# Double-buffering the load of the scatter tables' partial sums in the last layer's mean stage (SG, sums_in, and the sync and vector loops around them)

A Trainium2 kernel in raw Bass, reviewed for correctness before it was run.

## The reference

~~~python
import numpy as np
import jax
import jax.numpy as jnp
def _softmax(x, axis=-1):
    return jax.nn.softmax(x, axis=axis)
def _gelu(x):
    return jax.nn.gelu(x, approximate=True)
def _silu(x):
    return jax.nn.silu(x)
def _sigmoid(x):
    return jax.nn.sigmoid(x)
def _layernorm(x, axis=-1, eps=1e-05):
    m = jnp.mean(x, axis=axis, keepdims=True)
    v = jnp.var(x, axis=axis, keepdims=True)
    return (x - m) / jnp.sqrt(v + eps)
def _scatter_add(tgt, idx, src, axis=0):
    return tgt.at[idx].add(src)
def _segment_sum(src, seg, n):
    return jax.ops.segment_sum(src, seg, n)
kernel_name = 'mk_gnn_resnorm_d4_gnn_r8_c6932c'
def setup_inputs(seed: int=0):
    np.random.seed(seed)
    _w = jnp.asarray
    def _rec_inputs():
        import jax
        import jax.numpy as jnp
        _gk = jax.random.key(seed)
        x = -0.000202 + 1 * jax.random.normal(jax.random.fold_in(_gk, 1), (6250, 128), jnp.float32)
        _s = jax.random.randint(jax.random.fold_in(_gk, 2), (50000,), 0, 6250, jnp.int32)
        _d = jax.random.randint(jax.random.fold_in(_gk, 3), (50000,), 0, 6250, jnp.int32)
        _loop = jnp.arange(6250, dtype=jnp.int32)
        src = jnp.concatenate([_s, _d, _loop])
        dst = jnp.concatenate([_d, _s, _loop])
        _o = jnp.argsort(dst, stable=True)
        src = src[_o]
        dst = dst[_o]
        edge_attr_128 = -8.513e-05 + 0.999844 * jax.random.normal(jax.random.fold_in(_gk, 12), (106250, 128), jnp.float32)
        edge_weight = jax.random.uniform(jax.random.fold_in(_gk, 14), (106250,), jnp.float32, 0.0, 0.999999)
        return (x, src, dst, edge_attr_128, edge_weight)
    x, src, dst, edge_attr_128, edge_weight = _rec_inputs()
    def _L0_gnn_setup():
        import jax, jax.numpy as jnp
        import numpy as np
        N_NODES = 6250
        N_EDGES = 100000
        D_IN = 128
        D_OUT = 128
        key = jax.random.key(seed)
        ks = jax.random.split(key, 6)
        x = jax.random.normal(ks[0], (N_NODES, D_IN), dtype=jnp.float32)
        edge_src = jax.random.randint(ks[1], (N_EDGES,), 0, N_NODES)
        edge_dst = jax.random.randint(ks[2], (N_EDGES,), 0, N_NODES)
        edge_val = jax.random.uniform(ks[3], (N_EDGES,), dtype=jnp.float32)
        W = jax.random.normal(ks[4], (D_OUT, D_IN), dtype=jnp.float32) / np.sqrt(D_IN)
        b = jax.random.normal(ks[5], (D_OUT,), dtype=jnp.float32) * 0.01
        return {'x': x, 'edge_src': edge_src, 'edge_dst': edge_dst, 'edge_val': edge_val, 'W': W, 'b': b}
    _L0_gnn_all = _L0_gnn_setup()
    _L0_gnn_in = {k: v for k, v in _L0_gnn_all.items() if k in ('W', 'b')}
    del _L0_gnn_all
    def _L1_gnn_setup():
        import jax, jax.numpy as jnp
        import numpy as np
        N = 12500
        E = 200000
        D_IN = 128
        D_HID = 128
        def gcn_conv(x, src, dst, norm, W, b, n_nodes):
            h = x @ W
            msg = h[src] * norm[:, None]
            out = jax.ops.segment_sum(msg, dst, num_segments=n_nodes)
            return out + b
        def _prep_edges(edge_index, n_nodes):
            loops = jnp.arange(n_nodes, dtype=edge_index.dtype)
            src = jnp.concatenate([edge_index[0], loops])
            dst = jnp.concatenate([edge_index[1], loops])
            deg = jax.ops.segment_sum(jnp.ones_like(dst, dtype=jnp.float32), dst, num_segments=n_nodes)
            dinv = jnp.where(deg > 0, jax.lax.rsqrt(deg), 0.0)
            norm = dinv[src] * dinv[dst]
            return (src, dst, norm)
        key = jax.random.key(seed)
        k1, k2, k3, k4 = jax.random.split(key, 4)
        x = jax.random.normal(k1, (N, D_IN), dtype=jnp.float32)
        edge_index = jax.random.randint(k2, (2, E), 0, N, dtype=jnp.int64)
        s1 = 1.0 / np.sqrt(D_IN)
        s2 = 1.0 / np.sqrt(D_HID)
        W1 = jax.random.uniform(k3, (D_IN, D_HID), jnp.float32, -s1, s1)
        W2 = jax.random.uniform(k4, (D_HID, D_HID), jnp.float32, -s2, s2)
        b1 = jnp.zeros((D_HID,), jnp.float32)
        b2 = jnp.zeros((D_HID,), jnp.float32)
        return {'x': x, 'edge_index': edge_index, 'W1': W1, 'b1': b1, 'W2': W2, 'b2': b2}
    _L1_gnn_all = _L1_gnn_setup()
    _L1_gnn_in = {k: v for k, v in _L1_gnn_all.items() if k in ('W1', 'b1', 'W2', 'b2')}
    del _L1_gnn_all
    def _L2_gnn_setup():
        import jax, jax.numpy as jnp
        import numpy as np
        N_NODES = 2500
        N_EDGES = 80000
        D = 128
        EPS = 1e-05
        def _layernorm(x, g, b):
            mu = jnp.mean(x, axis=-1, keepdims=True)
            var = jnp.var(x, axis=-1, keepdims=True)
            return (x - mu) * jax.lax.rsqrt(var + EPS) * g + b
        key = jax.random.key(seed)
        ks = jax.random.split(key, 16)
        s = lambda fan_in: 1.0 / np.sqrt(fan_in)
        inp = {'h_V': jax.random.normal(ks[0], (N_NODES, D), jnp.float32), 'h_E': jax.random.normal(ks[1], (N_EDGES, D), jnp.float32), 'edge_idx': jax.random.randint(ks[2], (2, N_EDGES), 0, N_NODES, jnp.int64), 'W1': jax.random.uniform(ks[3], (3 * D, D), jnp.float32, -s(3 * D), s(3 * D)), 'b1': jnp.zeros((D,), jnp.float32), 'W2': jax.random.uniform(ks[4], (D, D), jnp.float32, -s(D), s(D)), 'b2': jnp.zeros((D,), jnp.float32), 'W3': jax.random.uniform(ks[5], (D, D), jnp.float32, -s(D), s(D)), 'b3': jnp.zeros((D,), jnp.float32), 'Wd1': jax.random.uniform(ks[6], (D, 4 * D), jnp.float32, -s(D), s(D)), 'bd1': jnp.zeros((4 * D,), jnp.float32), 'Wd2': jax.random.uniform(ks[7], (4 * D, D), jnp.float32, -s(4 * D), s(4 * D)), 'bd2': jnp.zeros((D,), jnp.float32), 'g1': jnp.ones((D,), jnp.float32), 'beta1': jnp.zeros((D,), jnp.float32), 'g2': jnp.ones((D,), jnp.float32), 'beta2': jnp.zeros((D,), jnp.float32)}
        return inp
    _L2_gnn_all = _L2_gnn_setup()
    _L2_gnn_in = {k: v for k, v in _L2_gnn_all.items() if k in ('W1', 'b1', 'W2', 'b2', 'W3', 'b3', 'Wd1', 'bd1', 'Wd2', 'bd2', 'g1', 'beta1', 'g2', 'beta2')}
    del _L2_gnn_all
    def _L3_gnn_setup():
        import jax, jax.numpy as jnp
        import numpy as np
        N = 6250
        D = 128
        E = 100000
        key = jax.random.key(seed)
        k1, k2, k3, k4 = jax.random.split(key, 4)
        x = jax.random.normal(k1, (N, D), dtype=jnp.float32)
        W = jax.random.normal(k2, (2 * D, D), dtype=jnp.float32) * (1.0 / np.sqrt(D))
        edge_src = jax.random.randint(k3, (E,), 0, N, dtype=jnp.int32)
        edge_dst = jax.random.randint(k4, (E,), 0, N, dtype=jnp.int32)
        edge_val = jnp.ones((E,), dtype=jnp.float32)
        return {'x': x, 'W': W, 'edge_src': edge_src, 'edge_dst': edge_dst, 'edge_val': edge_val}
    _L3_gnn_all = _L3_gnn_setup()
    _L3_gnn_in = {k: v for k, v in _L3_gnn_all.items() if k in ('W',)}
    del _L3_gnn_all
    return {'x': x, 'src': src, 'dst': dst, 'edge_attr_128': edge_attr_128, 'edge_weight': edge_weight, 'L0_gnn_W': _L0_gnn_in['W'], 'L0_gnn_b': _L0_gnn_in['b'], 'L1_gnn_W1': _L1_gnn_in['W1'], 'L1_gnn_b1': _L1_gnn_in['b1'], 'L1_gnn_W2': _L1_gnn_in['W2'], 'L1_gnn_b2': _L1_gnn_in['b2'], 'L2_gnn_W1': _L2_gnn_in['W1'], 'L2_gnn_b1': _L2_gnn_in['b1'], 'L2_gnn_W2': _L2_gnn_in['W2'], 'L2_gnn_b2': _L2_gnn_in['b2'], 'L2_gnn_W3': _L2_gnn_in['W3'], 'L2_gnn_b3': _L2_gnn_in['b3'], 'L2_gnn_Wd1': _L2_gnn_in['Wd1'], 'L2_gnn_bd1': _L2_gnn_in['bd1'], 'L2_gnn_Wd2': _L2_gnn_in['Wd2'], 'L2_gnn_bd2': _L2_gnn_in['bd2'], 'L2_gnn_g1': _L2_gnn_in['g1'], 'L2_gnn_beta1': _L2_gnn_in['beta1'], 'L2_gnn_g2': _L2_gnn_in['g2'], 'L2_gnn_beta2': _L2_gnn_in['beta2'], 'L3_gnn_W': _L3_gnn_in['W']}
def reference(x, src, dst, edge_attr_128, edge_weight, L0_gnn_W, L0_gnn_b, L1_gnn_W1, L1_gnn_b1, L1_gnn_W2, L1_gnn_b2, L2_gnn_W1, L2_gnn_b1, L2_gnn_W2, L2_gnn_b2, L2_gnn_W3, L2_gnn_b3, L2_gnn_Wd1, L2_gnn_bd1, L2_gnn_Wd2, L2_gnn_bd2, L2_gnn_g1, L2_gnn_beta1, L2_gnn_g2, L2_gnn_beta2, L3_gnn_W):
    import jax
    import jax.numpy as jnp
    def _L0_gnn_ref(x, edge_src, edge_dst, edge_val, W, b):
        import jax, jax.numpy as jnp
        import numpy as np
        N_NODES = 6250
        N_EDGES = 100000
        D_IN = 128
        D_OUT = 128
        msgs = edge_val[:, None] * x[edge_src]
        h = jax.ops.segment_sum(msgs, edge_dst, num_segments=N_NODES)
        out = jnp.einsum('nd,od->no', h, W) + b
        return jax.nn.relu(out)
    def _L1_gnn_ref(x, edge_index, W1, b1, W2, b2):
        import jax, jax.numpy as jnp
        import numpy as np
        N = 12500
        E = 200000
        D_IN = 128
        D_HID = 128
        def gcn_conv(x, src, dst, norm, W, b, n_nodes):
            h = x @ W
            msg = h[src] * norm[:, None]
            out = jax.ops.segment_sum(msg, dst, num_segments=n_nodes)
            return out + b
        def _prep_edges(edge_index, n_nodes):
            loops = jnp.arange(n_nodes, dtype=edge_index.dtype)
            src = jnp.concatenate([edge_index[0], loops])
            dst = jnp.concatenate([edge_index[1], loops])
            deg = jax.ops.segment_sum(jnp.ones_like(dst, dtype=jnp.float32), dst, num_segments=n_nodes)
            dinv = jnp.where(deg > 0, jax.lax.rsqrt(deg), 0.0)
            norm = dinv[src] * dinv[dst]
            return (src, dst, norm)
        n_nodes = x.shape[0]
        src, dst, norm = _prep_edges(edge_index, n_nodes)
        h = gcn_conv(x, src, dst, norm, W1, b1, n_nodes)
        h = jax.nn.relu(h)
        out = gcn_conv(h, src, dst, norm, W2, b2, n_nodes)
        return out
    def _L2_gnn_ref(h_V, h_E, edge_idx, W1, b1, W2, b2, W3, b3, Wd1, bd1, Wd2, bd2, g1, beta1, g2, beta2):
        import jax, jax.numpy as jnp
        import numpy as np
        N_NODES = 2500
        N_EDGES = 80000
        D = 128
        EPS = 1e-05
        def _layernorm(x, g, b):
            mu = jnp.mean(x, axis=-1, keepdims=True)
            var = jnp.var(x, axis=-1, keepdims=True)
            return (x - mu) * jax.lax.rsqrt(var + EPS) * g + b
        src_idx, tgt_idx = (edge_idx[0], edge_idx[1])
        n = h_V.shape[0]
        h_EV = jnp.concatenate([h_E, h_V[src_idx], h_V[tgt_idx]], axis=-1)
        h = jax.nn.relu(h_EV @ W1 + b1)
        h = jax.nn.relu(h @ W2 + b2)
        h_message = h @ W3 + b3
        msg_sum = jax.ops.segment_sum(h_message, tgt_idx, num_segments=n)
        cnt = jax.ops.segment_sum(jnp.ones((h_message.shape[0],), h_message.dtype), tgt_idx, num_segments=n)
        dh = msg_sum / cnt[:, None]
        h_V = _layernorm(h_V + dh, g1, beta1)
        dh = jax.nn.relu(h_V @ Wd1 + bd1) @ Wd2 + bd2
        h_V = _layernorm(h_V + dh, g2, beta2)
        return h_V
    def _L3_gnn_ref(x, W, edge_src, edge_dst, edge_val):
        import jax, jax.numpy as jnp
        import numpy as np
        N = 6250
        D = 128
        E = 100000
        n = x.shape[0]
        msgs = edge_val[:, None] * x[edge_dst]
        h1 = jax.ops.segment_sum(msgs, edge_src, num_segments=n)
        degree = jax.ops.segment_sum(edge_val, edge_src, num_segments=n)
        h1 = h1 / (degree[:, None] + 1e-06)
        h = jnp.concatenate([x, h1], axis=1)
        return h @ W
    edge_index = jnp.stack([src, dst])
    x = _layernorm(x + _L0_gnn_ref(x, src, dst, edge_weight, L0_gnn_W, L0_gnn_b), axis=-1)
    x = _layernorm(x + _L1_gnn_ref(x, edge_index, L1_gnn_W1, L1_gnn_b1, L1_gnn_W2, L1_gnn_b2), axis=-1)
    x = _layernorm(x + _L2_gnn_ref(x, edge_attr_128, edge_index, L2_gnn_W1, L2_gnn_b1, L2_gnn_W2, L2_gnn_b2, L2_gnn_W3, L2_gnn_b3, L2_gnn_Wd1, L2_gnn_bd1, L2_gnn_Wd2, L2_gnn_bd2, L2_gnn_g1, L2_gnn_beta1, L2_gnn_g2, L2_gnn_beta2), axis=-1)
    x = _layernorm(x + _L3_gnn_ref(x, L3_gnn_W, src, dst, edge_weight), axis=-1)
    return x
_drawn_inputs = setup_inputs
def setup_inputs(seed=0):
    import zlib
    import numpy as np
    out = dict(_drawn_inputs(seed))
    spreads = {'L1_gnn_b1': (0.0, 0.1),
     'L1_gnn_b2': (0.0, 0.1),
     'L2_gnn_b1': (0.0, 0.8),
     'L2_gnn_b2': (0.0, 0.487),
     'L2_gnn_b3': (0.0, 0.1),
     'L2_gnn_bd1': (0.0, 0.387),
     'L2_gnn_bd2': (0.0, 0.1),
     'L2_gnn_g1': (1.0, 0.2),
     'L2_gnn_beta1': (0.0, 0.1),
     'L2_gnn_g2': (1.0, 0.2),
     'L2_gnn_beta2': (0.0, 0.1)}
    factors = {'edge_attr_128': 8.0, 'L0_gnn_b': 8.0, 'L2_gnn_W1': 2.884}
    for name, (base, spread) in spreads.items():
        noise = np.random.default_rng([zlib.crc32(name.encode()), seed]).standard_normal(out[name].shape)
        drawn = base * np.exp(spread * noise) if base else spread * noise
        out[name] = jnp.asarray(drawn.astype(out[name].dtype))
    for name, factor in factors.items():
        out[name] = (out[name] * factor).astype(out[name].dtype)
    return out
~~~

## The kernel before

This version passed the check below.

Parts that the change does not touch are left out, as marked.

~~~python
import concourse.bass as bass
from concourse import mybir
from contextlib import ExitStack
P = 128
N_NODES = 6250
N_EDGES = 106250
BLOCKS = -(-N_NODES // P)
NODES = BLOCKS * P
GROUP = 7
GROUPS = BLOCKS // GROUP
SPAN = GROUP * P
HALF = 8
BATCH = 4
ITERATIONS = -(-N_EDGES // (P * HALF * 2))
CHUNKS = ITERATIONS * HALF * 2
EDGES = CHUNKS * P
CHUNKS_AHEAD = CHUNKS + 2 * HALF
STEPS = CHUNKS // BATCH
WIDE = NODES + P
ROW = P + 1
EPS = 1e-5
TABLES = BATCH
ZERO_PARTS = 10
ZERO_COLS = WIDE * ROW // P // ZERO_PARTS
def gnn_program(nc, x, edge_attr_t, first_dst, dst_t, src_t, weight_t, w0_t, w1, w2, e_w1, e_w2, e_w3,
                e_wd1, e_wd2, w_last, row_vectors, e_b1, e_b2, e_bd1, out):
    f32, bf16, i32, u32 = mybir.dt.float32, mybir.dt.bfloat16, mybir.dt.int32, mybir.dt.uint32
    ALU = mybir.AluOpType
    ACT = mybir.ActivationFunctionType
    AX = mybir.AxisListType
    ds = bass.ds
    with ExitStack() as ctx:
        def sb(name, shape, dt=f32):
            return ctx.enter_context(nc.sbuf_tensor(name, shape, dt))
        def sem(name):
            return ctx.enter_context(nc.semaphore(name))
        def dram(name, shape, dt=f32):
            return nc.dram_tensor(name, shape, dt, kind="Internal").ap()
# ... lines 39 to 44 left out
        count_row_d = dram("count_row_d", [NODES])
        sums_d = [dram(f"sums{t}", [WIDE, ROW]) for t in range(TABLES)]
        X = sb("X", [P, BLOCKS, P])
        acc = sb("acc", [P, WIDE])
# ... lines 49 to 59 left out
        EW2 = sb("EW2", [P, P])
        EW3 = sb("EW3", [P, P])
        EWd1 = sb("EWd1", [P, 4 * P])
        EWd2 = sb("EWd2", [P, 4, P])
        WL = sb("WL", [P, 2, P])
        vec = sb("vec", [P, 10, P])
        eb2 = sb("eb2", [P, 1])
        minus_b2 = sb("minus_b2", [P, P])
        eb1 = sb("eb1", [P, 1])
        ebd1 = sb("ebd1", [P, 4])
        iota = sb("iota", [P, P])
        iopI = sb("iopI", [P, 1], i32)
        iop = sb("iop", [P, 1])
        trash = sb("trash", [P, 1])
        ident = sb("ident", [P, P])
        lower = sb("lower", [P, P])
        ones = sb("ones", [P, P])
        pick_dst = sb("pick_dst", [3, P], bf16)
        pick_src = sb("pick_src", [3, P], bf16)
        zeros = sb("zeros", [P, ZERO_COLS])
        count_row = sb("count_row", [1, WIDE])
        count = sb("count", [P, BLOCKS])
        dinv = sb("dinv", [P, BLOCKS])
        cinv = sb("cinv", [P, BLOCKS])
        space = sb("space", [P, 8 * HALF * P])
        def in_space(at, *shape):
            n = shape[0] * shape[1]
            return space[:, at:at + n].rearrange("p (a b) -> p a b", b=shape[1])
        G, Gw, O, Win = ([in_space((2 * n + b) * HALF * P, HALF, P) for b in range(2)] for n in range(4))
        turned_rows = [space[:, (6 * HALF * P + n * SPAN // 2):(6 * HALF * P + (n + 1) * SPAN // 2)].bitcast(bf16)
                       .rearrange("p (a b) -> p a b", b=P) for n in range(3)]
        PQ = in_space(0, GROUP, 2 * P)
        HD = in_space(0, 4, SPAN)
        SG = in_space(0, TABLES, GROUP * ROW)
        S1 = acc[:, 0:GROUP * ROW]
        IX = [sb(f"IX{b}", [P, HALF], i32) for b in range(2)]
        rows3 = [sb(f"rows3{b}", [3, HALF * P], bf16) for b in range(2)]
        OT = [sb(f"OT{b}", [P, BATCH, P]) for b in range(2)]
        ET = [sb(f"ET{b}", [P, BATCH, P]) for b in range(2)]
        H1 = [sb(f"H1{b}", [P, BATCH, P]) for b in range(2)]
        H2 = [sb(f"H2{b}", [P, BATCH, P]) for b in range(2)]
        eq = H2[0]
        iotaI = H2[1][:, 0, :].bitcast(i32)
        Mw = [sb(f"Mw{b}", [P, BATCH, ROW]) for b in range(2)]
        R = [sb(f"R{b}", [P, BATCH, ROW]) for b in range(2)]
        RX = [sb(f"RX{b}", [P, BATCH], i32) for b in range(2)]
        stage = sb("stage", [P, SPAN])
        firstF = stage[0:1, 0:CHUNKS]
        A = sb("A", [P, GROUP, P])
        V = sb("V", [P, GROUP, P])
        T = sb("T", [P, GROUP, P])
        TX = sb("TX", [P, GROUP, P])
        XT = sb("XT", [P, SPAN])
        HT = V[:].rearrange("p a b -> p (a b)")
        repeats = HT[:, 0:CHUNKS]
        low_bits, high_bits = XT[:, 0:CHUNKS], HT[:, 0:CHUNKS]
        dstF = TX[:].rearrange("p a b -> p (a b)")[:, 0:CHUNKS]
        stats = [sb(f"stats{n}", [P, GROUP, 6]) for n in range(2)]
        mv = [sb(f"mv{n}", [P, GROUP, 2]) for n in range(2)]
        var = [sb(f"var{n}", [P, GROUP]) for n in range(2)]
        rstd = [sb(f"rstd{n}", [P, GROUP]) for n in range(2)]
        minus_mean = sb("minus_mean", [P, GROUP])
        shift = sb("shift", [P, GROUP])
        rstd_dinv = sb("rstd_dinv", [P, GROUP])
        degree = sb("degree", [P, GROUP])
        per_degree = sb("per_degree", [P, GROUP])
        minus_half = sb("minus_half", [P, BLOCKS])
        B = sb("B", [P, GROUP, P])
        ps = ctx.enter_context(nc.psum_tensor("ps", [P, 8, 512], f32))
        N_LOADS = 17 + 10
# ... lines 130 to 165 left out
        acc_set = [sem(f"acc_set{s}") for s in range(5)]
        pq_product = sem("pq_product")
        pq_ready = sem("pq_ready")
        pq_stored = sem("pq_stored")
        pad_stored = sem("pad_stored")
        e_loaded = [sem(f"e_loaded{b}") for b in range(2)]
        q_loaded = [sem(f"q_loaded{b}") for b in range(2)]
        e_positions = sem("e_positions")
        ot_made = sem("ot_made")
        o_made = sem("o_made")
        h1_product = sem("h1_product")
        h1_ready = sem("h1_ready")
        h2_product = sem("h2_product")
        h2_ready = sem("h2_ready")
        e_summed = sem("e_summed")
        e_added = sem("e_added")
        hid_product = sem("hid_product")
        hid_ready = sem("hid_ready")
        ffn_product = sem("ffn_product")
        ffn_read = sem("ffn_read")
        v_ready = sem("v_ready")
        tx_ready = sem("tx_ready")
        l_rows = [sem(f"l_rows{b}") for b in range(2)]
        l_win = [sem(f"l_win{b}") for b in range(2)]
        l_bc = sem("l_bc")
        l_ot = sem("l_ot")
        l_eq = sem("l_eq")
        m_product = sem("m_product")
        m_ready = sem("m_ready")
        r_product = sem("r_product")
        r_ready = sem("r_ready")
        scattered = [sem(f"scattered{j}") for j in range(TABLES)]
        r_free = sem("r_free")
        sums_in = sem("sums_in")
        sums_used = sem("sums_used")
        out_stored = sem("out_stored")
        block = ctx.enter_context(nc.Block())
        def bank(n, k=1):
            return ps[:, n:n + k, :].rearrange("p a b -> p (a b)")
        def blocks_of(ap, width=P, n=GROUP):
            return ap[:, 0:n * width].rearrange("p (a b) -> p a b", b=width)
        def along(ap, n=P):
            return ap.unsqueeze(2).broadcast_to([ap.shape[0], ap.shape[1], n])
        def over(ap, n):
            return ap.unsqueeze(1).broadcast_to([ap.shape[0], n, ap.shape[1]])
        def acc_group(g):
            return acc[:, ds(g * SPAN, SPAN)]
        def x_group(g):
            return X[:, ds(g * GROUP, GROUP), :]
        def window_starts(eng, kind, c, n):
            _, starts = nc.values_load_multi_w_load_instructions(
                first[0:1, ds(c, n)], engines=[kind], min_val=0, max_val=NODES - 1,
                skip_runtime_bounds_check_because="destinations are node numbers")
            return list(starts)
        class Steps:
            def __init__(self, eng):
                self.eng, self.base, self.k, self.i, self.per = eng, 0, 0, None, 0
            def __call__(self, ins):
                self.go(ins)
                self.wait(0)
            def go(self, ins):
                ins.then_inc(dve_step, 1)
                self.k += 1
            def wait(self, back):
                n = self.base + self.k - back
                self.eng.wait_ge(dve_step, n if self.i is None else self.i * self.per + n)
            def enter(self, i, per, start=0):
                self.base += self.k - start * per
                self.i, self.per, self.k = i, per, 0
                self.start = start
            def leave(self, end):
                assert self.k == self.per, (self.k, self.per)
                self.base += end * self.per
                self.i, self.k = None, 0
        @block.sync
        def _(sp):
            SP = mybir.EngineType.SP
# ... lines 243 to 270 left out
            def store_groups(s, table, ready):
                rows = table[0:NODES, :].rearrange("(b p) d -> p b d", p=P)
                with sp.Fori(0, GROUPS) as g:
                    sp.wait_ge(ready, g + 1)
                    sp.dma_start(rows[:, ds(g * GROUP, GROUP), :], T[:]).then_inc(t_stored[s], 16)
            store_groups(0, table1, t_ready[0])
            store_groups(1, table2, t_ready[1])
            def load_rows3(b, c, done):
                sp.dma_start(rows3[b][:], edge_rows3[:, ds(c, HALF), :].rearrange("r c e -> r (c e)")
                             ).then_inc(done, 16)
            sp.wait_ge(rows_out, 96)
# ... lines 282 to 289 left out
            with sp.Fori(0, GROUPS) as g:
                sp.wait_ge(pq_ready, g + 1)
                sp.dma_start(rows_p[:, ds(g * GROUP, GROUP), :], PQ[:, :, 0:P]).then_inc(pq_stored, 16)
                sp.dma_start(rows_q[:, ds(g * GROUP, GROUP), :], PQ[:, :, P:2 * P]).then_inc(pq_stored, 16)
            sp.wait_ge(pq_stored, 32 * GROUPS)
            sp.wait_ge(pad_stored, 32)
            def load_edges(i, b):
                c = i * 2 * HALF + b * HALF
                if not (type(i) is int and i == 0):
                    sp.wait_ge(h1_product, i * 4 + (2 * b - 2))
                sp.sem_inc(gate["sp"], 1)
                sp.dma_start(Gw[b].rearrange("p a b -> p (a b)"), edge_attr_t[:, ds(c * P, HALF * P)]
                             ).then_inc(e_loaded[b], 16)
                load_rows3(b, c, e_loaded[b])
                for j, n0 in enumerate(window_starts(sp, SP, c, HALF)):
                    sp.dma_start(Win[b][:, j, :], table_q[ds(n0, P), :]).then_inc(q_loaded[b], 16)
            for b in range(2):
                load_edges(0, b)
            with sp.Fori(1, ITERATIONS) as i:
                for b in range(2):
                    load_edges(i, b)
            store_groups(3, table_x, t_ready[3])
            sp.wait_ge(t_stored[3], 16 * GROUPS)
            def load_last(i, b):
                c = i * 2 * HALF + b * HALF
                if not (type(i) is int and i == 0):
                    sp.wait_ge(l_bc, i * 4 + (2 * b - 2))
                load_rows3(b, c, l_rows[b])
                if not (type(i) is int and i == 0):
                    sp.wait_ge(m_product, i * 4 + (2 * b - 2))
                sp.sem_inc(gate["sp"], 1)
                for j, n0 in enumerate(window_starts(sp, SP, c, HALF)):
                    sp.dma_start(Win[b][:, j, :], table_x[ds(n0, P), :]).then_inc(l_win[b], 16)
            for b in range(2):
                load_last(0, b)
            with sp.Fori(1, ITERATIONS) as i:
                for b in range(2):
                    load_last(i, b)
            for j in range(TABLES):
                sp.wait_ge(scattered[j], 16 * STEPS)
            def load_sums(g):
                sp.wait_ge(sums_used, g)
                for t in range(TABLES):
                    rows = sums_d[t][0:NODES, :].rearrange("(b p) d -> p b d", p=P)
                    sp.dma_start(SG[:, t, :].rearrange("p (a b) -> p a b", b=ROW),
                                 rows[:, ds(g * GROUP, GROUP), :]).then_inc(sums_in, 16)
            load_sums(0)
            with sp.Fori(1, GROUPS) as g:
                load_sums(g)
            sp.wait_ge(out_stored, 16 * GROUPS)
        @block.gpsimd
        def _(pool):
            nc.gpsimd.iota(iotaI, pattern=[[1, P]], base=0, channel_multiplier=0).then_inc(made_iota, 1)
            nc.gpsimd.iota(iopI[:], pattern=[[0, 1]], base=0, channel_multiplier=1).then_inc(made_iota, 1)
            nc.gpsimd.memset(zeros[:], 0.0).then_inc(made_iota, 1)
            nc.gpsimd.memset(acc[:], 0.0).then_inc(made_iota, 1)
            nc.gpsimd.memset(count_row[:], 0.0).then_inc(made_iota, 1)
            nc.gpsimd.memset(minus_half[:], -0.5).then_inc(made_iota, 1)
            nc.gpsimd.memset(srcI[:, CHUNKS:CHUNKS_AHEAD], 0).then_inc(made_iota, 1)
            pool.wait_ge(made_iota, 7)
            pool.wait_ge(loaded, 16 * N_LOADS)
            def gather_half(k, table, used, i, b):
                pool.wait_ge(idx_ready[k][b], i + 1)
                if used is not None:
                    pool.wait_ge(used[b], i)
                elif not (type(i) is int and i == 0):
                    pool.wait_ge(h1_product, i * 4 + (2 * b - 2))
                pool.sem_inc(gate["pool"], 1)
                for j in range(HALF):
                    pool.indirect_dma_start(
                        G[b][:, j, :], None, table,
                        bass.IndirectOffsetOnAxis(ap=IX[b][:, j:j + 1].bitcast(u32), axis=0),
                    ).then_inc(gathered[k][b], 16)
            def gathers(k, table, used):
                for b in range(2):
                    gather_half(k, table, used, 0, b)
                with pool.Fori(1, ITERATIONS) as i:
                    for b in range(2):
                        gather_half(k, table, used, i, b)
            def rsqrt(s, n, z):
                pool.wait_ge(var_ready[s], n + 1)
                nc.gpsimd.tensor_tensor(rstd[z][:], var[z][:], minus_half[:, 0:GROUP], ALU.pow).then_inc(root_ready[s], 1)
# ... lines 372 to 401 left out
            shifts(4, 2 * GROUPS - 1, GROUPS - 1, 1)
            pool.wait_ge(zeroed, 16 * TABLES * ZERO_PARTS)
            with pool.Fori(0, ITERATIONS * 2) as i:
                for q in range(2):
                    t = i * 2 + q
                    pool.wait_ge(r_ready, t + 1)
                    for j in range(BATCH):
                        pool.wait_ge(scattered[j], t * 16)
                        pool.sem_inc(gate["pool"], 1)
                        pool.indirect_dma_start(
                            sums_d[j],
                            bass.IndirectOffsetOnAxis(ap=RX[q][:, j:j + 1].bitcast(u32), axis=0),
                            R[q][:, j, :], None, compute_op=ALU.add,
                        ).then_inc(scattered[j], 16)
                    pool.sem_inc(r_free, 1)
# ... lines 417 to 420 left out
        def _(act):
            act.wait_ge(made_iota, 7)
            act.wait_ge(loaded, 16 * N_LOADS)
            def indices(k, b, i):
                nc.scalar.copy(IX[b][:], srcI[:, ds(i * 2 * HALF + b * HALF, HALF)]).then_inc(idx_ready[k][b], 1)
            def indices_ahead(k):
                for b in range(2):
# ... lines 428 to 435 left out
            with act.Fori(0, ITERATIONS) as i:
                for b in range(2):
# ... lines 438 to 442 left out
                    for j in range(HALF):
                        last = nc.scalar.activation(Gw[b][:, j, :], G[b][:, j, :], ACT.Copy,
                                                    scale=wt[:, ds(i * 2 * HALF + b * HALF + j, 1)])
                    last.then_inc(scaled[b], 1)
            def set_acc(s, g):
# ... lines 448 to 460 left out
            def end_of_layer(g):
                if not (type(g) is int and g < 1):
                    act.wait_ge(t_stored[3], g * 16)
                    act.wait_ge(x_kept[3], g)
# ... lines 465 to 480 left out
            set_acc(0, GROUPS - 1)
            for t in range(TABLES):
                parts = sums_d[t].rearrange("n d -> (n d)").rearrange("(a p f) -> a p f", p=P, f=ZERO_COLS)
                for a in range(ZERO_PARTS):
# ... lines 485 to 509 left out
            def relu_h1(t, par):
                act.wait_ge(h1_product, t + 1)
                if not (type(t) is int and t < 2):
                    act.wait_ge(h2_product, t - 1)
                nc.scalar.activation(H1[par][:].rearrange("p a b -> p (a b)"), bank(2 + par), ACT.Relu,
# ... lines 515 to 553 left out
            def weigh(i, q, b, t, par):
# ... lines 555 to 559 left out
                for j in range(BATCH):
                    nc.scalar.activation(Mw[par][:, j, 0:P], bank(2 + par)[:, j * P:(j + 1) * P], ACT.Copy,
                                         scale=wt[:, ds(c + j, 1)])
                nc.scalar.copy(Mw[par][:, :, P:ROW], wt[:, ds(c, BATCH)].unsqueeze(2)).then_inc(m_ready, 1)
            def evacuate_r(i, q, b, t, par):
                act.wait_ge(r_product, t + 1)
# ... lines 566 to 600 left out
        def _(dve):
            DVE = mybir.EngineType.DVE
# ... lines 603 to 646 left out
            def sums(k):
# ... lines 648 to 650 left out
                with dve.Fori(0, ITERATIONS) as i:
                    step.enter(i, per)
                    for b in range(2):
                        c = i * 2 * HALF + b * HALF
                        dve.wait_ge(summed[k][b], i + 1)
                        starts = window_starts(dve, DVE, c, HALF)
                        def add(j):
                            step.go(nc.vector.tensor_tensor(acc[:, ds(starts[j], P)], acc[:, ds(starts[j], P)],
                                                            bank(2 * b, 2)[:, j * P:(j + 1) * P], ALU.add))
# ... lines 660 to 663 left out
                        for j in range(HALF):
# ... lines 665 to 678 left out
                            if k == 0:
                                step.wait(1)
                                add_count(j)
                            step.wait(1 if k == 0 or (k == 2 and j < 5) else 0)
                            if k == 2 and j in (0, 3):
                                dve.sem_inc(eq_made[j // 3], 1)
# ... lines 685 to 689 left out
            def statistics(s, source, z=0, minus=False):
# ... lines 691 to 697 left out
                if minus:
                    nc.vector.tensor_scalar(minus_mean[:], mv[z][:, :, 0], -1.0, None, ALU.mult)
                nc.vector.tensor_scalar(var[z][:], mv[z][:, :, 1], EPS, None, ALU.add).then_inc(var_ready[s], 1)
            def root_of(s, g):
                dve.wait_ge(root_ready[s], g + 1)
# ... lines 703 to 709 left out
            def scaled_by(to, source, by, g, row):
                for j in range(GROUP):
                    last = nc.vector.scalar_tensor_tensor(to[:, j, :], source[:, j, :],
                                                          by[:, ds(g * GROUP + j, 1)], vec[:, row, :],
                                                          ALU.mult, ALU.add)
                return last
            D = blocks_of(bank(0, 2))
# ... lines 717 to 722 left out
            def group0(g, start):
                dve.wait_ge(t_ready[0], g)
                dve.wait_ge(product[0], g + 1)
                nc.vector.scalar_tensor_tensor(A[:], D, 0.0, x_group(g), ALU.max, ALU.add
                                               ).then_inc(product_read[0], 1)
                dve.wait_ge(product_read[0], g + 1)
# ... lines 729 to 731 left out
                if start:
                    dve.wait_ge(count_in, 16)
                    nc.vector.tensor_scalar(dinv[:], count[:], 1.0, None, ALU.add).then_inc(deg_made, 1)
                    nc.vector.reciprocal(cinv[:], count[:])
                    dve.wait_ge(root_made, 1)
                step(nc.vector.tensor_tensor(rstd_dinv[:], rstd[0][:], dinv[:, ds(g * GROUP, GROUP)], ALU.mult))
                wait_t_free(0, g)
                dve.sem_inc(gate["dve"], 1)
                normalise(T[:], A[:], 0, rstd_dinv).then_inc(t_ready[0], 1)
            group0(0, True)
            with dve.Fori(1, GROUPS) as g:
                step.enter(g, 3, 1)
                group0(g, False)
                step.leave(GROUPS)
            dve.wait_ge(acc_set[0], GROUPS)
            sums(1)
            with dve.Fori(0, GROUPS) as g:
# ... lines 749 to 752 left out
                wait_t_free(1, g)
                nc.vector.scalar_tensor_tensor(T[:], A[:], 0.0, along(dinv[:, ds(g * GROUP, GROUP)]),
                                               ALU.max, ALU.mult).then_inc(t_ready[1], 1)
            dve.wait_ge(acc_set[1], GROUPS)
            sums(2)
            step(nc.vector.tensor_scalar(repeats, repeats, 1.0, None, ALU.min))
            step(nc.vector.tensor_scalar(dstF, srcF[:], -1.0, trash[:, 0:1], ALU.mult, ALU.add))
            step(nc.vector.tensor_tensor(dstF, dstF, repeats, ALU.mult))
            nc.vector.tensor_tensor(rowI[:], dstF, srcF[:], ALU.add).then_inc(row_index, 1)
            with dve.Fori(0, GROUPS) as g:
                step.enter(g, 3)
                dve.wait_ge(t_ready[2], g)
                dve.wait_ge(product[2], g + 1)
                scaled_by(A[:], D, dinv, g, VB2).then_inc(product_read[2], 1)
                dve.wait_ge(product_read[2], g + 1)
                step(nc.vector.tensor_tensor(A[:], A[:], x_group(g), ALU.add))
                statistics(2, A[:])
                root_of(2, g)
# ... lines 771 to 773 left out
                normalise(T[:], A[:]).then_inc(t_ready[2], 1)
                step.leave(GROUPS)
            dve.wait_ge(acc_clear, 1)
            def spread(t, par):
                dve.wait_ge(e_positions, t + 1)
                if not (type(t) is int and t < 2):
                    dve.wait_ge(h1_product, t - 1)
                nc.vector.tensor_scalar(OT[par][:].rearrange("p a b -> p (a b)"), bank(par), iop[:, 0:1], None,
                                        ALU.is_equal).then_inc(ot_made, 1)
            def edge_onehot(i, b, t):
                if not (type(t) is int and t < 4):
                    dve.wait_ge(e_summed, t - 2)
                nc.vector.tensor_tensor(O[b][:], over(iota[:], HALF),
                                        along(dloc[:, ds(i * 2 * HALF + b * HALF, HALF)]),
                                        ALU.is_equal).then_inc(o_made, 1)
            def max_h2(t, par):
                dve.wait_ge(h2_product, t + 1)
                if not (type(t) is int and t < 2):
                    dve.wait_ge(e_summed, t - 1)
                nc.vector.tensor_tensor(H2[par][:], blocks_of(bank(4), P, BATCH), over(minus_b2[:], BATCH),
                                        ALU.max).then_inc(h2_ready, 1)
            def edge_adds(i, s, t):
                dve.wait_ge(e_summed, t + 1)
                starts = window_starts(dve, DVE, i * 2 * HALF + s * BATCH, BATCH)
                for j, n0 in enumerate(starts):
                    step.wait(0)
                    step.go(nc.vector.tensor_tensor(acc[:, ds(n0, P)], acc[:, ds(n0, P)],
                                                    bank(5 + s % 2)[:, j * P:(j + 1) * P], ALU.add))
                    yield
                step.wait(0)
                dve.sem_inc(e_added, 1)
            def edge_iteration(i, start, end):
                for s in range(4):
# ... lines 807 to 813 left out
                    next(adds, None)
                    if not (end and s == 3):
                        spread(t + 1, (s + 1) % 2)
                    next(adds, None)
                    if s % 2 == 0:
                        edge_onehot(i, s // 2, t)
                        next(adds, None)
                    if not (start and s == 0):
                        max_h2(t - 1, (s + 1) % 2)
                    for _ in adds:
# ... lines 824 to 826 left out
            with dve.Fori(1, ITERATIONS - 1) as i:
                step.enter(i, 4 * BATCH, 1)
                edge_iteration(i, False, False)
                step.leave(ITERATIONS - 1)
            edge_iteration(ITERATIONS - 1, False, True)
            max_h2(STEPS - 1, 1)
# ... lines 833 to 835 left out
            MLP = blocks_of(bank(6, 2))
            def before_mlp(g):
                dve.wait_ge(product[3], g + 1)
                scaled_by(A[:], D, cinv, g, VB3).then_inc(product_read[3], 1)
                dve.wait_ge(product_read[3], g + 1)
                step(nc.vector.tensor_tensor(A[:], A[:], x_group(g), ALU.add))
                statistics(3, A[:])
            def mlp_input(g):
# ... lines 844 to 847 left out
                dve.wait_ge(turned[3], g)
                nc.vector.tensor_tensor(V[:], A[:], over(vec[:, VBE1, :], GROUP), ALU.add).then_inc(v_ready, 1)
                dve.wait_ge(v_ready, g + 1)
            def behind_mlp(g):
                dve.wait_ge(ffn_product, g + 1)
                if not (type(g) is int and g < 1):
                    dve.wait_ge(t_ready[3], g)
                statistics(4, MLP, 1)
            def layer_end(g):
                dve.wait_ge(root_ready[4], g * 2 + 1)
                dve.sem_inc(gate["dve"], 1)
                normalise(B[:], MLP, 1).then_inc(ffn_read, 1)
                dve.wait_ge(ffn_read, g + 1)
                step(nc.vector.tensor_tensor(B[:], B[:], over(vec[:, VG2, :], GROUP), ALU.mult))
                step(nc.vector.tensor_tensor(B[:], B[:], over(vec[:, VBE2, :], GROUP), ALU.add))
                step(nc.vector.tensor_tensor(B[:], B[:], x_group(g), ALU.add))
                statistics(4, B[:], 1, True)
            before_mlp(0)
            mlp_input(0)
            with dve.Fori(0, GROUPS - 1) as g:
                step.enter(g, 3 + 2 + 2 + 5)
                before_mlp(g + 1)
                mlp_input(g + 1)
                behind_mlp(g)
                layer_end(g)
                step.leave(GROUPS - 1)
            behind_mlp(GROUPS - 1)
            layer_end(GROUPS - 1)
            def last_spread(i, s, t, par):
                dve.wait_ge(l_bc, t + 1)
                if not (type(t) is int and t < 2):
                    dve.wait_ge(m_product, t - 1)
                nc.vector.tensor_scalar(OT[par][:].rearrange("p a b -> p (a b)"), bank(6 * par), iop[:, 0:1], None,
                                        ALU.is_equal).then_inc(l_ot, 1)
                if not (type(t) is int and t < 2):
                    dve.wait_ge(r_product, t - 1)
                nc.vector.tensor_tensor(ET[par][:], blocks_of(bank(6 * par + 1), P, BATCH),
                                        along(srcF[:, ds(i * 2 * HALF + s * BATCH, BATCH)]), ALU.is_equal
                                        ).then_inc(l_eq, 1)
            for s in range(4):
                last_spread(0, s, s, s % 2)
            with dve.Fori(1, ITERATIONS) as i:
                for s in range(4):
                    last_spread(i, s, i * 4 + s, s % 2)
            def mean_rows(g):
                dve.wait_ge(sums_in, g * (16 * TABLES) + 16 * TABLES)
                nc.vector.tensor_reduce(S1, SG.rearrange("p t n -> p n t"), axis=AX.X, op=ALU.add
                                        ).then_inc(sums_used, 1)
                dve.wait_ge(sums_used, g + 1)
                S1v = S1.rearrange("p (a b) -> p a b", b=ROW)
                step(nc.vector.tensor_scalar(degree[:], S1v[:, :, P], 1e-6, None, ALU.add))
                step(nc.vector.reciprocal(per_degree[:], degree[:]))
                dve.wait_ge(turned[4], g)
                dve.sem_inc(gate["dve"], 1)
                nc.vector.tensor_copy(T[:], x_group(g))
                nc.vector.tensor_tensor(TX[:], S1v[:, :, 0:P], along(per_degree[:]), ALU.mult).then_inc(tx_ready, 1)
                dve.wait_ge(tx_ready, g + 1)
            def result(g):
                dve.wait_ge(product[4], g + 1)
                dve.wait_ge(out_stored, g * 16)
                nc.vector.tensor_tensor(A[:], D, x_group(g), ALU.add).then_inc(product_read[4], 1)
                dve.wait_ge(product_read[4], g + 1)
                statistics(5, A[:], 0, True)
            mean_rows(0)
            with dve.Fori(0, GROUPS - 1) as g:
                step.enter(g, 2 + 2)
                mean_rows(g + 1)
                result(g)
                step.leave(GROUPS - 1)
            result(GROUPS - 1)
        @block.tensor
        def _(pe):
            mm = nc.tensor.matmul
            pe.wait_ge(setup_dloc, 1)
            half_c = CHUNKS // 2
            for z in range(2):
                last = mm(bank(z)[:, 0:half_c], ones[0:1, :], firstF[0:1, z * half_c:(z + 1) * half_c],
                          start=True, stop=True)
            last.then_inc(setup_bc, 1)
            pe.wait_ge(setup_dloc, 2)
            mm(bank(1)[:, 0:P], T[:, 0, :], EW3[:], start=True, stop=True)
            for a in range(-(-CHUNKS // P)):
                n = min(P, CHUNKS - a * P)
                for source, at in ((dloc[:], 2), (low_bits, 4), (high_bits, 6)):
                    last = nc.tensor.transpose(bank(at, 2)[0:n, a * P:(a + 1) * P], source[:, a * P:a * P + n],
                                               ident[:])
            last.then_inc(setup_tr, 1)
            pe.wait_ge(setup_ev, 6)
            def sums(k):
                with pe.Fori(0, ITERATIONS) as i:
                    for b in range(2):
                        if k == 2:
                            pe.wait_ge(srow_in[b], i * 16 + 16)
                            for q in range(2):
                                pe.wait_ge(eq_made[q], i * 2 + b)
                                mm(bank(4 + q), pick_src[:], rows3[b][:, q * 512:(q + 1) * 512],
                                   start=True, stop=True).then_inc(src_bc, 1)
                        rows = Gw[b] if k == 0 else G[b]
                        pe.wait_ge(onehot[k][b], i + 1)
                        pe.wait_ge(added[k][b], i)
                        if k == 0:
                            for j in range(HALF):
# ... lines 950 to 954 left out
                        for j in range(HALF):
                            last = mm(bank(2 * b, 2)[:, j * P:(j + 1) * P], rows[:, j, :], O[b][:, j, :],
                                      start=True, stop=True)
                        last.then_inc(summed[k][b], 1)
# ... lines 959 to 998 left out
            def spread_positions(i, b, q, t, par):
                pe.wait_ge(e_loaded[b], i * 32 + 32)
                if not (type(t) is int and t < 2):
                    pe.wait_ge(ot_made, t - 1)
                mm(bank(par), pick_dst[:], rows3[b][:, q * 512:(q + 1) * 512], start=True, stop=True
                   ).then_inc(e_positions, 1)
            def first_product(i, b, q, t, par):
                pe.wait_ge(ot_made, t + 1)
                pe.wait_ge(gathered[3][b], i * (16 * HALF) + 16 * HALF)
                pe.wait_ge(q_loaded[b], i * (16 * HALF) + 16 * HALF)
                if not (type(t) is int and t < 2):
                    pe.wait_ge(h1_ready, t - 1)
                for j in range(BATCH):
# ... lines 1012 to 1016 left out
            def second_product(t, par):
                pe.wait_ge(h1_ready, t + 1)
                if not (type(t) is int and t < 1):
                    pe.wait_ge(h2_ready, t)
                for j in range(BATCH):
# ... lines 1022 to 1024 left out
            def window_sums(i, b, q, t, par):
                pe.wait_ge(h2_ready, t + 1)
                pe.wait_ge(o_made, i * 2 + (b + 1))
                if not (type(t) is int and t < 2):
                    pe.wait_ge(e_added, t - 1)
                for j in range(BATCH):
# ... lines 1031 to 1033 left out
            def edge_iteration(i, start, end):
                for s in range(4):
# ... lines 1036 to 1040 left out
                    first_product(i, s // 2, s % 2, t, s % 2)
                    if not (start and s == 0):
                        second_product(t - 1, (s + 1) % 2)
                    if s >= 2:
# ... lines 1045 to 1078 left out
            def last_bc(i, b, q, t):
                pe.wait_ge(l_rows[b], i * 16 + 16)
                if not (type(t) is int and t < 2):
                    pe.wait_ge(l_eq, t - 1)
                mm(bank(6 * q), pick_dst[:], rows3[b][:, q * 512:(q + 1) * 512], start=True, stop=True)
                mm(bank(6 * q + 1), pick_src[:], rows3[b][:, q * 512:(q + 1) * 512], start=True, stop=True
                   ).then_inc(l_bc, 1)
            def last_rows(i, b, q, t, par):
                pe.wait_ge(l_ot, t + 1)
                pe.wait_ge(l_win[b], i * (16 * HALF) + 16 * HALF)
                if not (type(t) is int and t < 2):
                    pe.wait_ge(m_ready, t - 1)
                for j in range(BATCH):
# ... lines 1092 to 1094 left out
            def last_merge(t, par):
                pe.wait_ge(m_ready, t + 1)
                pe.wait_ge(l_eq, t + 1)
                if not (type(t) is int and t < 1):
                    pe.wait_ge(r_ready, t)
                for j in range(BATCH):
# ... lines 1101 to 1135 left out
def kernel(**inputs):
# ... lines 1137 to 1164 left out
    for name, value in arrays.items():
        feeds[f"in_{name}"] = np.ascontiguousarray(value)
        args.append(nc.dram_tensor(f"in_{name}", value.shape, mybir.dt.from_np(value.dtype),
                                   kind="ExternalInput").ap())
    args.append(nc.dram_tensor("out_x", (NODES, P), mybir.dt.float32, kind="ExternalOutput").ap())
# ... lines 1170 to 1173 left out
~~~

## The change

The final stage reads four scatter-add tables back from DRAM group by group, sums them and divides by the degree. The change gives that read two SBUF buffers and one arrival semaphore per buffer, so that the load of the next group runs while the vector engine reduces the current one. The sync engine preloads two groups and then stays up to two groups ahead. The vector loop is unrolled by two so that each `mean_rows` call knows its buffer at build time.

~~~diff
--- before.py
+++ after.py
@@ -89,9 +89,9 @@
         turned_rows = [space[:, (6 * HALF * P + n * SPAN // 2):(6 * HALF * P + (n + 1) * SPAN // 2)].bitcast(bf16)
                        .rearrange("p (a b) -> p a b", b=P) for n in range(3)]
         PQ = in_space(0, GROUP, 2 * P)
         HD = in_space(0, 4, SPAN)
-        SG = in_space(0, TABLES, GROUP * ROW)
+        SG = [in_space(z * TABLES * GROUP * ROW, TABLES, GROUP * ROW) for z in range(2)]
         S1 = acc[:, 0:GROUP * ROW]
         IX = [sb(f"IX{b}", [P, HALF], i32) for b in range(2)]
         rows3 = [sb(f"rows3{b}", [3, HALF * P], bf16) for b in range(2)]
         OT = [sb(f"OT{b}", [P, BATCH, P]) for b in range(2)]
@@ -195,9 +195,9 @@
         r_product = sem("r_product")
         r_ready = sem("r_ready")
         scattered = [sem(f"scattered{j}") for j in range(TABLES)]
         r_free = sem("r_free")
-        sums_in = sem("sums_in")
+        sums_in = [sem(f"sums_in{z}") for z in range(2)]
         sums_used = sem("sums_used")
         out_stored = sem("out_stored")
         block = ctx.enter_context(nc.Block())
         def bank(n, k=1):
@@ -326,17 +326,21 @@
                 for b in range(2):
                     load_last(i, b)
             for j in range(TABLES):
                 sp.wait_ge(scattered[j], 16 * STEPS)
-            def load_sums(g):
-                sp.wait_ge(sums_used, g)
+            def load_sums(g, z):
+                if not (type(g) is int and g < 2):
+                    sp.wait_ge(sums_used, g - 1)
                 for t in range(TABLES):
                     rows = sums_d[t][0:NODES, :].rearrange("(b p) d -> p b d", p=P)
-                    sp.dma_start(SG[:, t, :].rearrange("p (a b) -> p a b", b=ROW),
-                                 rows[:, ds(g * GROUP, GROUP), :]).then_inc(sums_in, 16)
-            load_sums(0)
-            with sp.Fori(1, GROUPS) as g:
-                load_sums(g)
+                    sp.dma_start(SG[z][:, t, :].rearrange("p (a b) -> p a b", b=ROW),
+                                 rows[:, ds(g * GROUP, GROUP), :]).then_inc(sums_in[z], 16)
+            for z in range(2):
+                load_sums(z, z)
+            with sp.Fori(1, GROUPS // 2) as i:
+                for z in range(2):
+                    load_sums(i * 2 + z, z)
+            load_sums(GROUPS - 1, 0)
             sp.wait_ge(out_stored, 16 * GROUPS)
         @block.gpsimd
         def _(pool):
             nc.gpsimd.iota(iotaI, pattern=[[1, P]], base=0, channel_multiplier=0).then_inc(made_iota, 1)
@@ -888,11 +892,11 @@
                 last_spread(0, s, s, s % 2)
             with dve.Fori(1, ITERATIONS) as i:
                 for s in range(4):
                     last_spread(i, s, i * 4 + s, s % 2)
-            def mean_rows(g):
-                dve.wait_ge(sums_in, g * (16 * TABLES) + 16 * TABLES)
-                nc.vector.tensor_reduce(S1, SG.rearrange("p t n -> p n t"), axis=AX.X, op=ALU.add
+            def mean_rows(g, z, pair):
+                dve.wait_ge(sums_in[z], pair * (16 * TABLES) + 16 * TABLES)
+                nc.vector.tensor_reduce(S1, SG[z].rearrange("p t n -> p n t"), axis=AX.X, op=ALU.add
                                         ).then_inc(sums_used, 1)
                 dve.wait_ge(sums_used, g + 1)
                 S1v = S1.rearrange("p (a b) -> p a b", b=ROW)
                 step(nc.vector.tensor_scalar(degree[:], S1v[:, :, P], 1e-6, None, ALU.add))
@@ -907,14 +911,16 @@
                 dve.wait_ge(out_stored, g * 16)
                 nc.vector.tensor_tensor(A[:], D, x_group(g), ALU.add).then_inc(product_read[4], 1)
                 dve.wait_ge(product_read[4], g + 1)
                 statistics(5, A[:], 0, True)
-            mean_rows(0)
-            with dve.Fori(0, GROUPS - 1) as g:
-                step.enter(g, 2 + 2)
-                mean_rows(g + 1)
-                result(g)
-                step.leave(GROUPS - 1)
+            mean_rows(0, 0, 0)
+            with dve.Fori(0, GROUPS // 2) as i:
+                step.enter(i, 2 * (2 + 2))
+                mean_rows(i * 2 + 1, 1, i)
+                result(i * 2)
+                mean_rows(i * 2 + 2, 0, i + 1)
+                result(i * 2 + 1)
+                step.leave(GROUPS // 2)
             result(GROUPS - 1)
         @block.tensor
         def _(pe):
             mm = nc.tensor.matmul
~~~

## The check

The check is the build for the chip, then a run in the instruction-level simulator with its race detector on. The run must end, and the outputs must be finite and agree with the reference within bounds. The ways it can end:

A. it passes
B. a data race: two accesses to the same memory (SBUF, PSUM or DRAM) that nothing orders, a PSUM bank conflict among them
C. a semaphore race: a wait that different increments can meet, or an increment or clear that is not ordered with a wait and can change what the wait sees
D. deadlock or hang: instructions wait on each other for ever, whether the build finds the cycle, the simulator stops, or the run times out
E. NaN or inf turns up in an output or on the way
F. wrong values: finite, but they differ from the reference by more than the check allows
G. a read of memory that was never written or still holds another tile's data, or an access out of bounds
H. the build refuses the kernel: no space, an operand or instruction that the hardware rules do not allow, or a check of the builder such as low-precision accumulation
I. the chip stops the program with an error

## The review, before the run

**Sizes.** BLOCKS = 49, GROUPS = 7, ROW = 129 and TABLES = 4, so one SG buffer takes 4·7·129 = 3612 columns. `SG[0]` is 0..3612 and `SG[1]` is 3612..7224. `space` has 8·8·128 = 8192 columns, so both fit and are disjoint.

**New aliasing, the place that deserves the least trust.** `SG[1]` now covers the tail of `Gw[1]`, both `O` buffers, all of `Win[0]` and 56 columns of `Win[1]`. The old SG ended inside `Gw[1]`. `Win` is live in the last edge sweep: DMA writes it and the tensor engine reads it in `last_rows`.

The first loads follow `sp.wait_ge(scattered[j], 16 * STEPS)` for all four j. The last scatter (t = 207) waits `r_ready` ≥ 208. That follows `r_product`, which follows `pe.wait_ge(m_ready, t + 1)`. The `m_ready` increment must follow the scalar engine's read of the `last_rows` product; the wait itself lies in left-out lines. Every read of `Win` therefore precedes the load.

`O` and `Gw` are last read in the earlier edge sweep, before `t_ready[3]`, which the sync engine has already waited for. No visible view of `space` is used later: T, TX, A, V, XT and S1 lie in other tensors.

**Refill of a buffer.** `load_sums(g, z)` waits `sums_used` ≥ g − 1, so the reduce of group g − 2, the previous user of the same z, has completed. For g = 2 it waits for 1, and for g = 6 it waits for 5. Groups 0 and 1 need no wait because their buffers have no earlier SG user. Dropping the old `wait_ge(sums_used, 0)` loses nothing.

**Arrival counts.** Each load adds 4·16 = 64.
- `sums_in[0]` receives groups 0, 2, 4, 6. The waits are 64 for `mean_rows(0, 0, 0)`, then (i+1)·64+64 = 128, 192, 256.
- `sums_in[1]` receives groups 1, 3, 5. The waits are 64, 128, 192.

Load g + 2 on one semaphore is issued only after `sums_used` ≥ g + 1, hence after the wait for group g. Increments from two groups cannot mix within one semaphore. A single shared semaphore would have been unsafe with two groups in flight; the split avoids that. `sums_used` is raised only by the vector engine, in order.

**Loop coverage.** Sync loads 0, 1, then i = 1..2 gives 2, 3, 4, 5, then 6. Vector runs mean 0, then for i = 0..2 mean 2i+1, result 2i, mean 2i+2, result 2i+1, then result 6. All seven groups appear once in each, and the order mean(g+1), result(g) is unchanged. The waits on `turned[4]`, `product[4]`, `out_stored` and `tx_ready` keep their values.

**Step counter.** The old loop counted 4 steps over 6 trips; the new one counts 8 over 3. Both advance the base by 24, and the assertion in `leave` sees 2+2+2+2 = 8.

**Deadlock.** Sync waits only for reduces two groups back, whose loads are already issued. Vector waits for loads that sync can issue. No cycle is added.

**Bounds and operands.** The largest dynamic group is 6 in `mean_rows(i * 2 + 2, ...)`, so blocks 42..49 of 49. The sync loop reaches 5, and 6 is static. Affine loop indices such as `i * 2 + q` are already used in waits and slices. The reduce and DMA shapes are unchanged except for the base column.

**Numerics and uninitialised reads.** The four-table addition is the same. Each load fills all 3612 columns of its buffer. S1 is still single, but `tx_ready` is awaited before the next reduce.

**Builder resources.** One more semaphore is taken. The visible lists suggest a total below the 256 on the core, of which some are reserved. The four-DMA load after a wait without a `gate` increment was already present in the old `load_sums`.

Residual doubt lies in the left-out code: another use of `space` in the final stage, or a missing link in the `Win` chain.

Chances: A 0.90, B 0.04, C 0.01, D 0.01, E 0.005, F 0.015, G 0.005, H 0.01, I 0.005.

Forecast: A.

## The result

The version passed the check.

## Why

With GROUPS = 7, TABLES = 4 and ROW = 129, one SG buffer is 4·7·129 = 3612 columns. Two end at 7224 of the 8192 columns of `space`.

**Memory shared with earlier stages.** `SG[1]` covers columns 3612 to 7224: the tail of `Gw[1]`, both `O`, all of `Win[0]` and 56 columns of `Win[1]`. The last reader of `Win` is `last_rows` on the tensor engine. The first load follows `sp.wait_ge(scattered[j], 16 * STEPS)` for every j. The last scatters wait for `r_ready`, behind `act.wait_ge(r_product, t + 1)`, and the merge waits with `pe.wait_ge(m_ready, t + 1)`. The increments of `r_product` and `r_ready` and the link from `last_rows` to `weigh` lie in left-out lines; a simulator run with its race detector on passed over them. Had the preload been placed before the waits on `scattered`, the DMA could have overwritten windows that the tensor engine still needed (not run).

**Refill of a buffer.** `sp.wait_ge(sums_used, g - 1)` means that the reduce of group g − 2, the previous reader of the same buffer, has completed. The waits for g = 2 to 6 are 1 to 5. With g − 2 in its place, load 2 would have waited for 0 and could have overwritten `SG[0]` during the first reduce (not run).

**Arrival.** Each group adds 4·16 = 64 to its own semaphore. `sums_in[0]` is waited for at 64, 128, 192 and 256, and `sums_in[1]` at 64, 128 and 192. A new load on one of them is issued only after the reduce that followed the previous full count, so increments of two groups never mix there. With one shared semaphore, early increments of group 1 could have helped to reach group 0's 64. The Trainium skill's "DMA: Bandwidth & Descriptors" page reports stale data from two in-flight DMAs sharing a semaphore and asks for one per slot. Passing `i` instead of `i + 1` in `mean_rows(i * 2 + 2, 0, i + 1)` would have let group 2 start on group 0's count (not run).

**Coverage.** Sync loads 0 and 1, then 2 to 5 in two trips, then 6 into buffer 0. Vector takes mean 0, then means 1 to 6 and results 0 to 5 in three trips, then result 6. A final load into buffer 1 would have left `sums_in[0]` at 192 and the wait for 256 unmet (not run).

**Step counter.** Each trip makes 2+2+2+2 = 8 steps, which is the `2 * (2 + 2)` passed to `step.enter`. Three trips of 8 advance the base by 24, as six trips of 4 did. A count of 4 would have tripped the assertion in `leave` while the kernel was built.

**S1 and the outputs.** S1 stays single. `dve.wait_ge(tx_ready, g + 1)` ends each `mean_rows`, so the next reduce cannot overwrite S1 before its last reader has finished.

The pass does not show how much time the overlap saves, nor which link of a chain through left-out lines does the ordering.

## On a chip

The check gives no chip time, and this version was not run on a chip, so the gain from overlapping the loads is open. The skill's DMA page says that the DMA engines of one transfer finish independently; the waits for full multiples of 64 on one semaphore per buffer, seen in the code, fit that rule.

## The review in hindsight

The forecast was right. The step that decided it was the refill and arrival count taken together: "Load g + 2 on one semaphore is issued only after `sums_used` ≥ g + 1, hence after the wait for group g." That one relation closes both the buffer reuse and the mixing of increments. The review also placed its least trust well, on the columns that the second buffer newly takes from `Win`.

One inventory was short. The list of what `SG[1]` overlays leaves out `turned_rows`, which spans columns 6144 to 7488 of the same `space` and is a different view from `Win`. The sync engine's `sp.wait_ge(rows_out, 96)` stands long before the loads of the sums; its name suggests the stores of those rows, but the lines that raise it are left out. The blanket sentence "No visible view of `space` is used later" covered the view without naming it.

## What to carry to other kernels

When a single buffer becomes two, work out three numbers for each trip: which earlier user of the same buffer the refill wait covers, how many increments each arrival semaphore has then received, and which index the last odd trip uses. Give each buffer in flight its own DMA semaphore, as the Trainium skill's DMA page asks. If the second buffer is carved out of shared scratch, list every view that overlaps its new columns and find the wait that ends each one's last use.
